# A change to a kernel

A Trainium2 kernel in raw Bass. Each change is traced through the code before it is run; then its result is given, and at the end why.

## The inputs

From the reference program:

~~~python
kernel_name = 'mk_decoder_preln_d2_seqx_r4_d52c7d'
~~~

The reference program's inputs, by name, type and shape:

~~~text
x: float32 [2, 1024, 256]
ctx_1024: float32 [2, 64, 256]
L0_attn_Wq: float32 [256, 1024]
L0_attn_Wkv: float32 [256, 2048]
L0_attn_Wo: float32 [1024, 256]
L0_attn_bo: float32 [256]
L0_attn_rel_emb: float32 [32, 16]
L0_xattn_Wq: float32 [256, 512]
L0_xattn_Wk: float32 [256, 512]
L0_xattn_Wv: float32 [256, 512]
L0_xattn_Wo: float32 [512, 256]
L0_xattn_bo: float32 [256]
L0_ffn_norm_weight: float32 [256]
L0_ffn_gate_weight: bfloat16 [8, 256]
L0_ffn_gate_bias: bfloat16 [8]
L0_ffn_mlp1_weight: bfloat16 [8, 512, 256]
L0_ffn_mlp1_bias: bfloat16 [8, 512]
L0_ffn_mlp2_weight: bfloat16 [8, 256, 256]
L0_ffn_mlp2_bias: bfloat16 [8, 256]
L1_attn_la_wqs: float32 [16, 256, 64]
L1_attn_la_wks: float32 [16, 256, 64]
L1_attn_la_wvs: float32 [16, 256, 64]
L1_attn_la_pw: float32 [1024, 256]
L1_attn_la_pb: float32 [256]
L1_attn_la_g: float32 [256]
L1_attn_la_b: float32 [256]
L1_attn_lf_w1: float32 [256, 1024]
L1_attn_lf_b1: float32 [1024]
L1_attn_lf_w2: float32 [1024, 256]
L1_attn_lf_b2: float32 [256]
L1_attn_lf_g: float32 [256]
L1_attn_lf_b: float32 [256]
L1_attn_sa_wqs: float32 [16, 256, 64]
L1_attn_sa_wks: float32 [16, 256, 64]
L1_attn_sa_wvs: float32 [16, 256, 64]
L1_attn_sa_pw: float32 [1024, 256]
L1_attn_sa_pb: float32 [256]
L1_attn_sa_g: float32 [256]
L1_attn_sa_b: float32 [256]
L1_attn_pf_w1: float32 [256, 1024]
L1_attn_pf_b1: float32 [1024]
L1_attn_pf_w2: float32 [1024, 256]
L1_attn_pf_b2: float32 [256]
L1_attn_pf_g: float32 [256]
L1_attn_pf_b: float32 [256]
L1_xattn_W_qa: float32 [8, 256, 256]
L1_xattn_b_qa: float32 [8, 256]
L1_xattn_W_ka: float32 [8, 256, 256]
L1_xattn_b_ka: float32 [8, 256]
L1_xattn_W_va: float32 [8, 256, 256]
L1_xattn_b_va: float32 [8, 256]
L1_xattn_W_qt: float32 [8, 256, 256]
L1_xattn_b_qt: float32 [8, 256]
L1_xattn_W_kt: float32 [8, 256, 256]
L1_xattn_b_kt: float32 [8, 256]
L1_xattn_W_vt: float32 [8, 256, 256]
L1_xattn_b_vt: float32 [8, 256]
L1_xattn_W_o: float32 [8, 256, 256]
L1_xattn_b_o: float32 [8, 256]
L1_xattn_W_ffn: float32 [8, 256, 256]
L1_xattn_b_ffn: float32 [8, 256]
L1_xattn_gamma: float32 [8, 256]
L1_xattn_beta: float32 [8, 256]
L1_xattn_gating_factor: float32 [8]
L1_ffn_Wg: float32 [256, 8]
L1_ffn_A: float32 [8, 256, 16]
L1_ffn_B: float32 [8, 16, 256]
~~~

## The kernel

This version passes the check below. Parts that the changes do not touch are left out, as marked.

~~~python
import math
from contextlib import ExitStack
import numpy as np
import concourse.bass as bass
from concourse import mybir
F32 = mybir.dt.float32
F32R = mybir.dt.float32r
BF16 = mybir.dt.bfloat16
ALU = mybir.AluOpType
ACT = mybir.ActivationFunctionType
AX = mybir.AxisListType
P = 128
D = 256
KC = D // P
B, T = 2, 1024
N = B * T
# ... lines 17 to 20 left out
CP = PT * P
NP = N // CP
BP = T // CP
EPS = 1e-5
H0, DH = 16, 64
HP = H0 // 2
# ... lines 27 to 29 left out
E0, I0 = 8, 256
LIMIT, ALPHA = 7.0, 1.702
SEG = 32
FF = 1024
# ... lines 34 to 36 left out
STRIP = T + T - P
HUGE = 3.0e38
class Signals:
# ... lines 40 to 45 left out
    def reserve(self, names):
        for name in names.split():
# ... lines 48 to 99 left out
def norm_buffers(sb, name, tiles=PT):
# ... lines 101 to 139 left out
def part_projected(pe, sig, banks, stage, s, weight, cols, count):
    for u in range(count // 2):
        bank = banks.take(pe, stage, s * (count // 2) + u)
        for i in range(2):
            m = 2 * u + i
            for k in range(KC):
                last = pe.matmul(bank[:, i * CP:(i + 1) * CP], weight[:, k, m * P:(m + 1) * P], cols[:, k, :],
                                 start=k == 0, stop=k == KC - 1)
        last.then_inc(sig(f"{stage}_ps"), 1)
def part_rows(pe, sig, banks, stage, n, cols, weight, pieces, width=D):
    bank = banks.take(pe, stage, n)
    for t in range(PT):
        for k in range(pieces):
            last = pe.matmul(bank[:, t * D:t * D + width], cols[:, k, t * P:(t + 1) * P], weight[:, k, :],
# ... lines 154 to 157 left out
def split_projected(pe, sig, banks, stage, s, weight, cols, count, parts=None):
    terms = passes(KC)
    for u in parts or range(count // 2):
        bank = banks.take(pe, stage, s * (count // 2) + u)
        for i in range(2):
            m = 2 * u + i
            for n, (wp, cp, k) in enumerate(terms):
                last = pe.matmul(bank[:, i * CP:(i + 1) * CP], weight[:, wp, k, m * P:(m + 1) * P], cols[:, cp, k, :],
                                 start=n == 0, stop=n == len(terms) - 1)
        last.then_inc(sig(f"{stage}_ps"), 1)
def split_rows(pe, sig, banks, stage, n, cols, weight, pieces):
    terms = passes(pieces)
    bank = banks.take(pe, stage, n)
    for t in range(PT):
        for i, (wp, cp, k) in enumerate(terms):
            last = pe.matmul(bank[:, t * D:(t + 1) * D], cols[:, cp, k, t * P:(t + 1) * P], weight[:, wp, k, :],
# ... lines 174 to 216 left out
def prepare(nc, A, S, K, psum, hT, raw, W):
    ident, identb, mhalf = K["ident"], K["identb"], K["mhalf"]
    with ExitStack() as ctx:
        sig = Signals(nc, "s")
        def sb(name, shape, dt=F32):
            return ctx.enter_context(nc.sbuf_tensor(f"s_{name}", shape, dt))
        x, h = sb("x", [P, NCH, NT, D]), sb("h", [P, NCH, NT, D])
        norms = [norm_buffers(sb, f"n{c}", NT) for c in range(NCH)]
        emb, hot, table = sb("emb", [BUCKETS, H0]), sb("hot", [BUCKETS, 2 * T]), sb("table", [H0, 2 * T])
        ctxT, pe_, hc = sb("ctxT", [P, KC, P]), sb("pe", [P, KC, NKEY]), sb("hc", [P, KC, P])
        wk, wv = sb("wk", [P, KC, 512]), sb("wv", [P, KC, 512])
        kb, vrow = sb("kb", [P, B * WIN, 4, 2 * WK]), sb("vrow", [P, 512])
# ... lines 229 to 234 left out
        ek = sb("ek", [P, B, 2, KC, 4 * NKEY])
        ev = sb("ev", [P, B, D])
# ... lines 237 to 239 left out
        with nc.Block() as block:
            @block.sync
            def _(sp):
# ... lines 243 to 247 left out
                for wn in range(B * WIN):
                    sp.dma_start(S["vb"][wn, :, :], zero[:, :]).then_inc(sig("st_zero"), 16)
                sp.wait_ge(sig("st_zero"), 16 * B * WIN)
                sp.wait_ge(sig("bv_out"), 1)
                for hd in range(XH):
                    dst = S["vb"].rearrange("w (h k) n -> h w k n", h=XH)[hd, :, :, hd * DH:(hd + 1) * DH]
                    sp.dma_start(dst, vrow[:, hd * DH:(hd + 1) * DH]).then_inc(sig("st"), 16)
# ... lines 255 to 264 left out
            def _(g):
# ... lines 266 to 273 left out
                for b in range(B):
# ... lines 275 to 281 left out
            def _(a):
# ... lines 283 to 286 left out
                for dst, src in ((ctxT[:, :, :], A["ctxT"]), (pe_[:, :, :], A["posT"]),
                                 (wk[:, :, :], A["b_wk"]), (wv[:, :, :], A["b_wv"])):
# ... lines 289 to 292 left out
                a.dma_start(raw[:, :, :].rearrange("p k n -> p (k n)"), A["a_wqkv"][0, :, :]).then_inc(sig("ld_raw"), 16)
                for c in range(4):
                    a.wait_ge(sig("table_ps"), c + 1)
                    a.activation(table[:, c * 512:(c + 1) * 512], psum[0:H0, c, :], ACT.Copy).then_inc(sig("table_out"), 1)
# ... lines 297 to 300 left out
                for hd in range(2):
                    for hp in range(4):
                        keys = psum[hd * DH:(hd + 1) * DH, 4, hp * P:(hp + 1) * P].rearrange("p (w k) -> p w k", k=WK)
                        last = a.activation(kb[hd * DH:(hd + 1) * DH, :, hp, hd * WK:(hd + 1) * WK], keys, ACT.Copy)
                    last.then_inc(sig("kb_out"), 1)
                a.wait_ge(sig("ld_raw"), 16)
                a.activation(W[:, 0, :, :], raw[:, :, :], ACT.Copy).then_inc(sig("w_hi"), 1)
                for u, (c, k) in enumerate(units):
                    a.wait_ge(sig("hT_ps"), u + 1)
                    a.activation(hT[0][:, k, c * CH:(c + 1) * CH], psum[:, empty[u][0], :], ACT.Copy).then_inc(sig("hT_hi"), 1)
            @block.tensor
            def _(pe):
                pe.wait_ge(sig("ld_table"), 32)
                for c in range(4):
                    pe.matmul(psum[0:H0, c, :], emb[:, :], hot[:, c * 512:(c + 1) * 512],
                              start=True, stop=True).then_inc(sig("table_ps"), 1)
                pe.wait_ge(sig("hc"), B)
                for hp in range(4):
                    for k in range(KC):
                        last = pe.matmul(psum[:, 4, hp * P:(hp + 1) * P], wk[:, k, hp * P:(hp + 1) * P], hc[:, k, :],
                                         start=k == 0, stop=k == KC - 1)
                last.then_inc(sig("bk_ps"), 1)
                for k in range(KC):
                    last = pe.matmul(psum[:, 5, :], hc[:, k, :], wv[:, k, :], start=k == 0, stop=k == KC - 1)
# ... lines 325 to 335 left out
                for s in range(2):
                    for b in range(B):
# ... lines 338 to 351 left out
            def _(v):
# ... lines 353 to 360 left out
                v.tensor_copy(identb[:, :], ident[:, :])
                v.wait_ge(sig("bv_ps"), 1)
                v.tensor_copy(vrow[:, :], psum[:, 5, :]).then_inc(sig("bv_out"), 1)
                v.wait_ge(sig("gate"), 1)
                v.wait_ge(sig("zeroed"), 3)
                chain(v.tensor_scalar(gate[:, :], gate[:, :], EHD ** -0.5, None, ALU.mult))
                for s in range(2):
                    v.wait_ge(sig("ek_ps"), s + 1)
                    for m in range(KC):
                        i = 2 * s + m
                        for sw, dst in ((0, t1), (1, t2)):
                            chain(v.scalar_tensor_tensor(dst[:, i, :], psum[:, 6 + s, (sw * KC + m) * P:(sw * KC + m + 1) * P],
                                                         be[:, 2 * s + sw, m:m + 1], cs[:, sw, :], ALU.add, ALU.mult))
                        chain(v.tensor_tensor(t1[:, i, :], t1[:, i, :], t2[:, i, :], ALU.add))
                        chain(v.tensor_scalar(t1[:, i, :], t1[:, i, :], gate[:, 0:1] if s else EHD ** -0.5, None, ALU.mult))
                    for hd in range(4):
                        rows = slice(hd * EHD, (hd + 1) * EHD)
                        for b in range(B):
                            last = v.tensor_copy(ek[rows, b, s, :, hd * NKEY:(hd + 1) * NKEY],
                                                 t1[rows, 2 * s:2 * s + 2, b * NKEY:(b + 1) * NKEY])
                        last.then_inc(sig("ek_out"), 1)
                v.wait_ge(sig("ev_ps"), 1)
                v.tensor_tensor(ev[:, :, :], psum[:, 0, :].rearrange("p (b n) -> p b n", b=B),
                                over_tiles(bev[:, :], B), ALU.add).then_inc(sig("ev_out"), 1)
                v.wait_ge(sig("w_hi"), 1)
                v.tensor_tensor(W[:, 1, :, :], raw[:, :, :], W[:, 0, :, :].bitcast(F32), ALU.subtract)
                for u, (c, k) in enumerate(units):
                    v.wait_ge(sig("hT_hi"), u + 1)
                    cols = slice(c * CH, (c + 1) * CH)
                    v.tensor_tensor(hT[1][:, k, cols], psum[:, empty[u][0], :], hT[0][:, k, cols].bitcast(F32), ALU.subtract)
        return [sig]
def self_attention(nc, A, S, K, psum, early):
    ident = K["ident"]
    with ExitStack() as ctx:
        def sb(name, shape, dt=F32, lies=None):
            if lies is not None:
                move_on(nc, ctx, f"a_{name}", lies)
# ... lines 398 to 408 stand in the diff
        sm = sb("sm", [P, RING, T])
        mn, rsum = sb("mn", [P, SUMS]), sb("rsum", [P, SUMS])
        pT = sb("pT", [P, 2, 2, KT, GQ])
        o = sb("o", [P, 2, GQ])
        blocks = [(pair, b) for pair in range(HP) for b in range(B)]
        tiles = [(pair, b, qt) for pair, b in blocks for qt in range(KT)]
        NI, NG = len(tiles), len(tiles) // 2
        parts = [("k", 0), ("k", 1), ("q", 0), ("q", 1)] + [("v", c) for c in range(KT // 2)]
        NU = len(parts)
        ACT_V = NU - 4
        units = [(pair, b, what, c) for pair, b in blocks for what, c in parts]
        bank_p, bank_o = psum[:, 7, :], psum[:, 6, :]
        def unit_bank(u):
            return psum[:, u, :] if u < NU else bank_p
        def scores_banks(hl):
            return psum[:, 2 * hl:2 * hl + 2, :]
        def probs(st, j):
            n, hl = st // 2, st % 2
            qt = tiles[n][2]
            return pT[:, n // 2 % 2, hl, 4 * j:4 * j + 4, (qt % 2) * P:(qt % 2 + 1) * P]
        sig = Signals(nc, "a")
        with nc.Block() as block:
            @block.sync
            def _(sp):
                def load_strips(pair):
                    for hl in range(2):
                        row = S["table"][pair * 2 + hl:pair * 2 + hl + 1, :]
                        sp.dma_start(strip[:, pair % 2, hl, :],
                                     bass.AP(row.tensor, row.offset, [[1, P], [1, STRIP]])).then_inc(sig(f"ld_strip{pair % 2}"), 16)
                def load_raw(pair):
                    sp.dma_start(raws[pair % 2][:, :, :].rearrange("p k n -> p (k n)"),
                                 A["a_wqkv"][pair, :, :]).then_inc(sig(f"ld_raw{pair % 2}"), 16)
                load_strips(0)
                load_raw(1)
                load_strips(1)
                for g in range(NG):
                    pair, b, qt = tiles[2 * g]
                    sp.wait_ge(sig("o_out"), g + 1)
                    sp.dma_start(S["oT"][pair, :, b * T + qt * P:b * T + qt * P + GQ], o[:, g % 2, :]).then_inc(sig(f"st{g % 2}"), 16)
                    if g % 8 == 2 and pair + 2 < HP:
                        sp.wait_ge(sig("w_lo"), pair + 1)
                        load_raw(pair + 2)
                    if g % 8 == 7 and pair + 2 < HP:
# ... lines 452 to 461 left out
            def _(pe):
                def scores(n):
# ... lines 464 to 469 left out
                    for c in range(2):
                        k = slice(c * CH, (c + 1) * CH)
                        for i, (qq, kk) in enumerate(((QH, KH), (QL, KH), (QH, KL))):
                            for hl in range(2):
                                rows = slice(hl * DH, (hl + 1) * DH)
# ... lines 475 to 488 left out
                def values(g, half):
# ... lines 490 to 496 left out
                    for kt in range(half * KT // 2, (half + 1) * KT // 2):
                        for hl in range(2):
                            rows = slice(hl * DH, (hl + 1) * DH)
# ... lines 500 to 503 left out
                def project(u):
                    pair, b, what, c = units[u]
                    bank, W = unit_bank(u), Ws[pair % 2]
# ... lines 507 to 511 left out
                    tok = slice(b * T + c * CH, b * T + (c + 1) * CH)
                    if what in "qk":
                        col = slice(0, P) if what == "q" else slice(P, 2 * P)
                        for i, (ws, hs, k) in enumerate(terms):
                            last = pe.matmul(bank, W[:, ws, k, col], hT[hs][:, k, tok], start=i == 0, stop=i == len(terms) - 1)
                    else:
                        for t in range(2):
                            tile = slice(b * T + (2 * c + t) * P, b * T + (2 * c + t + 1) * P)
                            for k in range(KC):
                                pe.matmul(bank[:, t * 2 * P:(t + 1) * 2 * P].rearrange("p (s n) -> p s n", s=2), hT[0][:, k, tile],
                                          W[:, :, k, 2 * P:3 * P], start=k == 0, stop=False)
                            for k in range(KC):
                                last = pe.matmul(bank[:, t * 2 * P:t * 2 * P + P], hT[1][:, k, tile], W[:, 0, k, 2 * P:3 * P],
# ... lines 525 to 541 left out
            def _(a):
# ... lines 543 to 557 left out
                def project(u):
# ... lines 559 to 561 left out
                    if what == "k":
                        if u % NU == 0 and u >= 2 * NU:
                            a.wait_ge(sig("scores"), 2 * KT * (u // NU - 1))
                        last = a.activation(KH[:, b, c * CH:(c + 1) * CH], bank, ACT.Copy)
                    elif what == "q":
                        last = a.activation(QH[:, b, (1 - c) * CH:(2 - c) * CH], bank[:, ::-1], ACT.Copy, scale=-DH ** -0.5)
# ... lines 568 to 572 left out
                def split(pair):
# ... lines 574 to 576 left out
                    a.activation(Ws[pair % 2][:, 0, :, :], raws[pair % 2][:, :, :], ACT.Copy).then_inc(sig("w_hi"), 1)
# ... lines 578 to 581 left out
                for n in range(NI):
# ... lines 583 to 592 left out
                    if n % (2 * KT) == 2 and n // (2 * KT) + 1 < HP:
                        split(n // (2 * KT) + 1)
# ... lines 595 to 597 left out
            def _(g):
                def scaled(st):
                    at = st % SUMS
                    g.wait_ge(sig("inverse"), st + 1)
                    g.tensor_tensor(sm[:, st % RING, :], sm[:, st % RING, :], rsum[:, at:at + 1].broadcast_to([P, T]),
# ... lines 603 to 609 left out
            def _(v):
                def biased(st):
# ... lines 612 to 619 left out
                    v.tensor_tensor_reduce(out=sm[:, st % RING, :], in0=scores_banks(hl).rearrange("p c n -> p (c n)"),
                                           in1=strip[:, pair % 2, hl, qt * P:qt * P + T],
# ... lines 622 to 630 left out
                def project(u):
# ... lines 632 to 634 left out
                    if what == "k":
                        tok = slice(c * CH, (c + 1) * CH)
                        last = v.tensor_tensor(KL[:, b, tok], bank, KH[:, b, tok].bitcast(F32), ALU.subtract)
                    elif what == "q":
                        tok = slice((1 - c) * CH, (2 - c) * CH)
                        last = v.scalar_tensor_tensor(QL[:, b, tok], bank[:, ::-1], -DH ** -0.5, QH[:, b, tok].bitcast(F32),
# ... lines 641 to 645 left out
                def split(pair):
                    v.wait_ge(sig("w_hi"), pair)
                    v.tensor_tensor(Ws[pair % 2][:, 1, :, :], raws[pair % 2][:, :, :], Ws[pair % 2][:, 0, :, :].bitcast(F32),
# ... lines 649 to 654 left out
                for n in range(NI):
# ... lines 656 to 665 left out
                    if n % (2 * KT) == 3 and n // (2 * KT) + 1 < HP:
                        split(n // (2 * KT) + 1)
# ... lines 668 to 676 left out
def mixture_rows(A, S, slots, s):
    oT, x, kb, vb = slots[s % 2]
    tok = slice(s * CP, (s + 1) * CP)
    return [(oT[:, :, :], S["oT"][:, :, tok].rearrange("h p n -> p h n")),
# ... lines 681 to 683 left out
LINE = 128
def past_to(at, lies):
    return at + (lies - at) % LINE
def move_on(nc, ctx, name, lies):
    skip = (lies - nc.sbuf_base) % LINE
    if skip:
        ctx.enter_context(nc.sbuf_tensor(f"{name}_lies", [P, skip // 4], F32))
def mixture_slot(nc, ctx, r):
    return [ctx.enter_context(nc.sbuf_tensor(f"b_{name}_in{r}", shape, F32))
            for name, shape in (("oT", [P, HP, CP]), ("x", [P, PT, D]), ("kb", [P, 4 * 2 * WK]), ("vb", [P, 512]))]
def mixture_early(nc, ctx, A, S):
    def sb(name, shape, dt=F32):
        return ctx.enter_context(nc.sbuf_tensor(f"b_{name}", shape, dt))
    early = {"have": Signals(nc, "bw"), "nw": sb("nw", [P, D]), "gw": sb("gw", [P, KC, E0], BF16), "gb": sb("gb", [P, E0], BF16),
             "wo": sb("wo", [P, HP, D]), "wo_at": nc.sbuf_base - HP * D * 4, "slot": mixture_slot(nc, ctx, 0),
             "bo_a": sb("bo_a", [P, D]), "bo_b": sb("bo_b", [P, D]),
             "bwq": sb("wq", [P, KC, 512]), "bwq_at": nc.sbuf_base - KC * 512 * 4, "bwo": sb("bwo", [P, 4, D])}
    early["weights"] = [("wo", early["wo"][:, :, :], A["a_wo"]), ("bias", early["bo_a"][:, :], A["a_bo"]),
                        ("bias", early["bo_b"][:, :], A["b_bo"]), ("wq", early["bwq"][:, :, :], A["b_wq"]),
                        ("bwo", early["bwo"][:, :, :], A["b_wo"]), ("gate", early["nw"][:, :], A["m_nw"]),
                        ("gate", early["gw"][:, :, :], A["m_gw"]), ("gate", early["gb"][:, :], A["m_gb"])]
    early["rows"] = mixture_rows(A, S, [early["slot"]], 0)
    return early
def cross_and_mixture(nc, ctx, A, S, K, psum, early, old):
    ident, identb, mhalf, rev = K["ident"], K["identb"], K["mhalf"], K["rev"]
    sig, have = Signals(nc, "b"), early["have"]
    sig.reserve("ay_out ay_ps bT_hi bT_out bT_ps b_exp b_inv b_probs bn_eps bn_h bn_rstd bn_stats bn_var bp_out bp_ps bq_out bq_ps "
                "br_out br_ps bs_out bs_ps bv_hi bv_out bv_ps by_out by_ps ld0 ld1 m2_out m2_ps mT_out mT_ps m_act m_combine m_exp "
                "m_gap m_hi m_lo m_ms m_normed m_out m_rms m_ss mb_out mb_ps mc_out mc_ps mg_out mg_ps mn_eps mn_h mn_rstd "
                "mn_stats mn_var ones st0 st1 ug_out ug_ps ul_out ul_ps v_chain w_hi w_lo wide x1_bo x3 x_bo")
    have.reserve("rows0 rows1 w1 w2b")
    def sb(name, shape, dt=F32, lies=None):
        if lies is not None:
            move_on(nc, ctx, f"b_{name}", lies)
        return ctx.enter_context(nc.sbuf_tensor(f"b_{name}", shape, dt))
    wo, bwq, bwo, bo_a, bo_b, nw, gw, gb = (early[n] for n in ("wo", "bwq", "bwo", "bo_a", "bo_b", "nw", "gw", "gb"))
    w2b = sb("w2b", [P, E0, KC, D], BF16)
# ... lines 721 to 736 stand in the diff
    b2b, b2 = sb("b2b", [E0, D], BF16), sb("b2", [E0, D])
    XR = 3
    x2, x3 = sb("x2", [P, XR, PT, D]), sb("x3", [P, 2, PT, D])
    bn, mn = norm_buffers(sb, "bn"), norm_buffers(sb, "mn")
    mx = sb("mx", [P, G])
    xc, nr, nT = sb("xc", [P, 2, PT, D], BF16), sb("nr", [P, PT, D], BF16), sb("nT", [P, 2, KC, CP], BF16)
    ss, junk = sb("ss", [P, PT]), sb("junk", [P, PT, D])
    lg, comb = sb("lg", [P, PT, E0], BF16), sb("comb", [P, 2, PT, E0])
    lgf = sb("lgf", [P, PT, E0])
    two = top_two_buffers(sb, "top")
    cT = sb("cT", [E0, 2, CP])
# ... lines 748 to 754 stand in the diff
    def order(s):
        every = [("up", s - 2, 0), ("up", s - 2, 1), ("up", s - 2, 2), ("ay", s, 0), ("mb", s - 2, 0),
                 ("down", s - 2, 0), ("up", s - 2, 3), ("mT", s - 1, 0), ("down", s - 2, 1), ("bT", s, 0),
                 ("up", s - 2, 4), ("mg", s - 1, 0), ("bq", s, 0), ("down", s - 2, 2), ("bs", s, 0), ("up", s - 2, 5),
                 ("down", s - 2, 3), ("down", s - 2, 4), ("bp", s, 0), ("up", s - 2, 6), ("mc", s - 1, 0),
                 ("up", s - 2, 7), ("bv", s, 0), ("down", s - 2, 5), ("by", s, 0), ("down", s - 2, 6),
                 ("down", s - 2, 7)]
        if s == NP:
            every = [("up", s - 2, 0), ("up", s - 2, 1), ("up", s - 2, 2), ("next", 0, "columns"), ("mb", s - 2, 0),
                     ("mT", s - 1, 0), ("down", s - 2, 0), ("up", s - 2, 3), ("down", s - 2, 1), ("next", 0, "q0"),
                     ("up", s - 2, 4), ("mg", s - 1, 0), ("down", s - 2, 2), ("next", 0, "q1"), ("up", s - 2, 5),
                     ("down", s - 2, 3), ("next", 0, "q2"), ("down", s - 2, 4), ("up", s - 2, 6), ("mc", s - 1, 0),
                     ("up", s - 2, 7), ("down", s - 2, 5), ("next", 0, "q3"), ("down", s - 2, 6), ("down", s - 2, 7)]
        if s == NP + 1:
            every = [("up", s - 2, n) for n in range(4)] + [("mb", s - 2, 0)]
            for n in range(4):
                every += [("down", s - 2, n), ("up", s - 2, n + 4)]
                if n in (0, 2):
                    every += [("next", 0, f"k{n // 2}")]
            every += [("down", s - 2, 4), ("next", 0, "k2"), ("down", s - 2, 5), ("next", 0, "k3"), ("down", s - 2, 6),
                      ("down", s - 2, 7)]
        return [(stage, p, n) for stage, p, n in every if 0 <= p < NP]
    every_step = range(NP + 2)
    turns = Turns(psum)
    following = Signals(nc, "g")
    units = []
    for s in every_step:
        for stage, p, n in order(s):
            if stage == "next":
                units += [(following, "dT" if n == "columns" else "d" + n[0], 0 if n == "columns" else int(n[1]))]
            elif stage == "up":
                units += [(sig, "ug", p * E0 + n), (sig, "ul", p * E0 + n)]
            elif stage == "down":
                units += [(sig, "m2", p * E0 + n)]
            elif stage in ("bq", "bv"):
                units += [(sig, stage, 2 * p + i) for i in range(2)]
            else:
# ... lines 792 to 802 left out
    weights = [("w2b", w2b[:, :, :, :], A["m_w2"]), ("w2b", b1b[:, :, :, :], A["m_b1"]), ("w2b", b2b[:, :], A["m_b2"]),
               ("w1", w1[:, :, :], A["m_w1"])]
    def sync(sp, then):
# ... lines 806 to 810 left out
        def store(s):
# ... lines 812 to 815 left out
            grid = S["x3p"].rearrange("(b i s t l) d -> b s l i t d", b=B, i=SEG, s=BP, t=PT)
# ... lines 817 to 839 left out
    def tensor(pe, then):
        def attention(stage, s):
            r = s % 2
            if stage == "ay":
                loaded(pe, s)
                pe.wait_ge(have("wo"), 16)
                part_rows(pe, sig, banks, "ay", s, slots[r][0], wo, HP)
# ... lines 847 to 849 left out
            elif stage == "bq":
                pe.wait_ge(sig("bT_out"), s + 1)
                pe.wait_ge(sig("w_lo"), 1)
                split_projected(pe, sig, banks, "bq", s, bwq2, hT, 4)
            elif stage == "bs":
                pe.wait_ge(sig("bq_out"), 2 * (s + 1))
                bank = banks.take(pe, "bs", s)
                for t in range(PT):
                    for m in range(4):
                        cols = slice(t * P + m * 2 * WK, t * P + (m + 1) * 2 * WK)
                        last = pe.matmul(bank[:, cols], qT[:, m, t * P:(t + 1) * P],
# ... lines 861 to 877 left out
            elif stage == "by":
                pe.wait_ge(sig("bv_out"), 2 * (s + 1))
                pe.wait_ge(sig("w_lo"), 2)
                split_rows(pe, sig, banks, "by", s, bo, bwo2, 4)
# ... lines 882 to 907 left out
        def up(s, e):
            pe.wait_ge(have("w1"), 16)
            pe.wait_ge(sig("ones"), 4)
            pe.wait_ge(sig("br_out"), 1)
            for part, stage in enumerate(("ug", "ul")):
                bank = banks.take(pe, stage, s * E0 + e)
                for m in range(KC):
                    at = e * 2 * I0 + part * I0 + m * P
                    half = bank[:, m * CP:(m + 1) * CP]
                    for k in range(KC):
                        last = pe.matmul(half, w1[:, k, at:at + P], nT[:, s % 2, k, :],
# ... lines 919 to 922 left out
        def down(s, e):
# ... lines 924 to 926 left out
            parts = [(half, k) for half in (act_hi, act_lo) for k in range(KC)]
            for t in range(PT):
                for i, (half, k) in enumerate(parts):
                    last = pe.matmul(bank[:, t * D:(t + 1) * D], half[:, e % 2, k, t * P:(t + 1) * P], w2[:, e, k, :],
# ... lines 931 to 947 left out
    def scalar(a, then):
        load_weights(a, have, weights)
        for name, raw, both in split:
            a.wait_ge(have(name), 16)
            a.activation(both[:, 0, :, :], raw[:, :, :], ACT.Copy).then_inc(sig("w_hi"), 1)
# ... lines 953 to 961 left out
        def high(s, e):
# ... lines 963 to 966 left out
            a.activation(act_hi[:, e % 2, :, :], act[:, e % 2, :, :], ACT.Copy).then_inc(sig("m_hi"), 1)
# ... lines 968 to 972 left out
        for s in every_step:
# ... lines 974 to 1009 left out
            if front:
                a.wait_ge(sig("bT_ps"), s + 1)
                a.activation(hT[:, 0, :, :], halves(banks("bT", s)), ACT.Copy).then_inc(sig("bT_hi"), 1)
# ... lines 1013 to 1015 left out
            if front:
                for u in range(2):
                    a.wait_ge(sig("bq_ps"), 2 * s + u + 1)
                    a.activation(qT[:, 2 * u:2 * u + 2, :], halves(banks("bq", 2 * s + u)), ACT.Copy,
                                 scale=DH ** -0.5).then_inc(sig("bq_out"), 1)
# ... lines 1021 to 1052 left out
            if front:
                for u in range(2):
                    a.wait_ge(sig("bv_ps"), 2 * s + u + 1)
                    a.activation(bo[:, 0, 2 * u:2 * u + 2, :], halves(banks("bv", 2 * s + u)), ACT.Copy).then_inc(sig("bv_hi"), 1)
# ... lines 1057 to 1061 left out
    def gpsimd(g, then):
        def low(s, e):
            n = s * E0 + e
            g.wait_ge(sig("m_hi"), n + 1)
            g.tensor_tensor(act_lo[:, e % 2, :, :], act[:, e % 2, :, :], act_hi[:, e % 2, :, :].bitcast(F32),
# ... lines 1067 to 1113 left out
    def vector(v, then):
        chain = Chain(v, sig("v_chain"))
        def low_part(i):
            name, raw, both = split[i]
            v.wait_ge(sig("w_hi"), i + 1)
            v.tensor_tensor(both[:, 1, :, :], raw[:, :, :], both[:, 0, :, :].bitcast(F32), ALU.subtract).then_inc(sig("w_lo"), 1)
        def low_columns(s):
# ... lines 1121 to 1123 left out
            v.tensor_tensor(hT[:, 1, :, :], halves(banks("bT", s)), hT[:, 0, :, :].bitcast(F32),
                            ALU.subtract).then_inc(sig("bT_out"), 1)
        def low_outputs(s):
            for u in range(2):
# ... lines 1128 to 1130 left out
                v.tensor_tensor(bo[:, 1, 2 * u:2 * u + 2, :], halves(banks("bv", 2 * s + u)),
                                bo[:, 0, 2 * u:2 * u + 2, :].bitcast(F32), ALU.subtract).then_inc(sig("bv_out"), 1)
# ... lines 1133 to 1162 left out
        for s in every_step:
# ... lines 1164 to 1303 left out
            if s == 0:
                v.wait_ge(have("w2b"), 16 * 3)
                v.tensor_copy(b2[:, :], b2b[:, :])
                v.tensor_copy(b1[:, :, :], b1b[:, :, 0, :])
                v.tensor_copy(b1l[:, :].rearrange("p (e k) -> p e k", e=E0), b1b[:, :, 1, :])
                v.tensor_copy(w2[:, :, :, :], w2b[:, :, :, :]).then_inc(sig("wide"), 1)
                v.memset(b1r[:, :], 0.0).then_inc(sig("ones"), 1)
                v.tensor_copy(pick[:, :, :], ident[:, 0:NB].rearrange("p (n o) -> p n o", o=1).broadcast_to([P, NB, CP])).then_inc(sig("ones"), 1)
                v.wait_ge(sig("ones"), 2)
                v.memset(b1r[ONE:ONE + 1, :], 1.0).then_inc(sig("ones"), 1)
                v.memset(pick[ONE:ONE + 1, :, :], 1.0).then_inc(sig("ones"), 1)
                v.wait_ge(sig("wide"), 1)
                v.wait_ge(have("gate"), 16 * 3)
            if back:
                weighted(q, 6)
                weighted(q, 7)
                summed(q)
            if middle:
                v.wait_ge(sig("m_combine"), s)
    return {"signals": [sig, have], "where": where, "following": following, "turns": turns, "sync": sync, "tensor": tensor,
            "scalar": scalar, "gpsimd": gpsimd, "vector": vector}
def group_attentions(nc, A, S, K, psum, before):
    ident, mhalf, eye = K["ident"], K["mhalf"], K["eye"]
    NG = 2 * NP
    def local(s):
        return s < NP
    def phase(s):
        return s // NP
    sig, have = before["following"], Signals(nc, "gw")
    sig.reserve("a1 a1_b2 dT_hi dT_out dT_ps d_exp d_inv d_probs d_scaled d_turned dk_out dk_ps dl_eps dl_h dl_rstd dl_stats "
                "dl_var dn_eps dn_h dn_rstd dn_stats dn_var do_hi do_out do_ps dq_out dq_ps ds_out ds_ps dv_out dv_ps dy_out dy_ps "
                "e_pb f1_out f1_ps fT_hi fT_out fT_ps fn_eps fn_h fn_rstd fn_stats fn_var fy_out fy_ps g_chain h1_hi h1_lo ld_e0 "
                "ld_e1 ld_res0 ld_res1 ld_x0 ld_x1 result st v_chain w_hi w_lo")
    have.reserve("b1 pw rows0 rows1 vec w1 w2 wk wq wv")
    room, where = before["where"], {}
    def over(holder, name, shape, dt=F32, lies=None):
        where[name] = room[holder] = room[holder] if lies is None else past_to(room[holder], lies)
        room[holder] += (math.prod(shape[1:]) * 4 + 31) // 32 * 32
        return nc.alloc_sbuf_tensor_at(f"g_{name}", shape, dt, offset=where[name])
    def weight(holder, name, pieces, width, lies):
# ... lines 1344 to 1362 stand in the diff
    vec = over("free", "vec", [P, 2, 6, D])
    b1 = over("free", "b1", [P, 2, FF // P])
    mx = over("free", "mx", [P, 2, H0])
    def stores(s):
        return 16 * (P // SEG * min(s, NP) + max(s - NP, 0))
    whole_h1 = (z, hid)
    names = [name for name, _, _ in split]
    WQ, WK_, WV, PW, W1, W2 = range(len(split))
    def whole(i):
        return split[i][2][:, :, :]
    def ready(s, i):
        return len(split) * phase(s) + i + 1
    dl, dn, fn = (norm_buffers(lambda name, shape: over("free", name, shape), n) for n in ("dl", "dn", "fn"))
    units = []
    for s in range(NG):
        back = s > 0
        if back:
            units += [("dq", 4 * s + 2), ("dq", 4 * s + 3), ("dy", s - 1)]
            units += [("dk", 4 * s + i) for i in range(4)]
        units += [("dv", 4 * s), ("dv", 4 * s + 1), ("ds", 4 * s), ("ds", 4 * s + 1), ("dv", 4 * s + 2), ("dv", 4 * s + 3)]
        if back:
            units += [("fT", s - 1)]
        units += [("ds", 4 * s + 2), ("ds", 4 * s + 3)]
        if s + 1 < NG:
            units += [("dT", s + 1)]
        if back:
            units += [("f1", 4 * (s - 1) + i) for i in range(4)]
        units += [("do", 4 * s + i) for i in range(4)]
        if s + 1 < NG:
            units += [("dq", 4 * s + 4), ("dq", 4 * s + 5)]
        if back:
            units += [("fy", s - 1)]
    turns = before["turns"]
    turns.add(sig, units, range(8))
    banks = turns.of(sig)
    def grouped(columns, g):
        return columns.rearrange("p m (t g q) -> p t m g q", t=PT, q=SEG)[:, :, :, g, :]
    def output(s, g):
        return banks("do", 4 * s + g).rearrange("p (t m q) -> p t m q", t=PT, m=HP)
# ... lines 1402 to 1412 left out
    def load_first(sp):
        for s in range(2):
            load_rows(sp, have, s, [rows_in(s)])
        sp.dma_start(whole(WQ), A["la_wq"]).then_inc(have("wq"), 16)
# ... lines 1417 to 1425 left out
    def sync(sp, then):
# ... lines 1427 to 1446 left out
        def store(s):
            at = s % NP * CP
            sp.wait_ge(sig("result"), s + 1)
            if local(s):
                grid = S["a2p"].rearrange("(b i s t l) d -> b s l i t d", b=B, i=SEG, s=BP, t=PT)
# ... lines 1452 to 1482 left out
    def queries(pe, s, units):
        pe.wait_ge(sig("dT_out"), s + 1)
        pe.wait_ge(sig("w_lo"), ready(s, WQ))
        split_projected(pe, sig, banks, "dq", s, wq, eT, HP, units)
    def keys_of(pe, s, units):
        pe.wait_ge(sig("w_lo"), ready(s, WK_))
        split_projected(pe, sig, banks, "dk", s, wk, eT, HP, units)
# ... lines 1490 to 1496 left out
    def tensor(pe, then):
        def scores(s, t):
            for par in range(2):
                bank = banks.take(pe, "ds", 4 * s + 2 * t + par)
                half_rows = slice(par * DH, (par + 1) * DH)
                for m in range(HP):
                    for q in range(P // SEG):
                        tok = slice(t * P + q * SEG, t * P + (q + 1) * SEG)
                        last = pe.matmul(bank[q * SEG:(q + 1) * SEG, m * SEG:(m + 1) * SEG],
                                         qT[half_rows, m, tok], kT[half_rows, m, tok], start=True, stop=True)
                last.then_inc(sig("ds_ps"), 1)
        def values(s, t):
# ... lines 1509 to 1513 left out
            for m in range(HP):
                for par in range(2):
                    for g in range(P // SEG):
                        part = slice(g * SEG, (g + 1) * SEG)
                        last = pe.matmul(banks("do", 4 * s + g)[par * DH:(par + 1) * DH, (t * HP + m) * SEG:(t * HP + m + 1) * SEG],
                                         val[part, t, (2 * m + par) * DH:(2 * m + par + 1) * DH],
                                         prT[part, t, par * HP + m, :], start=True, stop=True)
                        if t == PT - 1 and m == HP - 1 and par == 1:
                            last.then_inc(sig("do_ps"), 1)
        def own_values(s, t):
            pe.wait_ge(sig("w_lo"), ready(s, WV))
            for n in range(2):
                bank = banks.take(pe, "dv", 4 * s + 2 * t + n)
                terms = passes(KC)
                for i, (we, ce, k) in enumerate(terms):
                    last = pe.matmul(bank, eT[:, ce, k, t * P:(t + 1) * P], wv[:, we, k, n * 512:(n + 1) * 512],
                                     start=i == 0, stop=i == len(terms) - 1)
                last.then_inc(sig("dv_ps"), 1)
        for s in range(NG + 1):
# ... lines 1533 to 1535 left out
            if back:
                pe.wait_ge(sig("do_out"), 4 * s)
                pe.wait_ge(sig("w_lo"), ready(s - 1, PW))
                split_rows(pe, sig, banks, "dy", s - 1, oT, pw, HP)
# ... lines 1540 to 1556 left out
            if back:
                pe.wait_ge(sig("fT_out"), s)
                pe.wait_ge(sig("w_lo"), ready(s - 1, W1))
                split_projected(pe, sig, banks, "f1", s - 1, w1, zT, FH)
# ... lines 1561 to 1567 left out
            if back:
                pe.wait_ge(sig("h1_lo"), 4 * s)
                pe.wait_ge(sig("w_lo"), ready(s - 1, W2))
                split_rows(pe, sig, banks, "fy", s - 1, h1, w2, FH)
    def high_part(a, ph, i):
        a.wait_ge(have(names[i]), 16 * (ph + 1))
        a.activation(split[i][1][:, 0, :, :], whole(i), ACT.Copy).then_inc(sig("w_hi"), 1)
    def high_columns(a, s):
# ... lines 1576 to 1578 left out
        a.activation(eT[:, 0, :, :], halves(banks("dT", s)), ACT.Copy).then_inc(sig("dT_hi"), 1)
    def scaled_queries(a, s, units):
        for u in units:
# ... lines 1582 to 1584 left out
            a.activation(qT[:, 2 * u:2 * u + 2, :], halves(banks("dq", 4 * s + u)), ACT.Copy,
                         scale=DH ** -0.5).then_inc(sig("dq_out"), 1)
    def scalar(a, then):
# ... lines 1588 to 1590 left out
        for s in range(NG + 1):
# ... lines 1592 to 1611 left out
            if back:
# ... lines 1613 to 1615 left out
                a.activation(zT[:, 0, :, :], halves(banks("fT", s - 1)), ACT.Copy).then_inc(sig("fT_hi"), 1)
# ... lines 1617 to 1622 left out
            if back:
# ... lines 1624 to 1627 left out
                for u in range(4):
# ... lines 1629 to 1637 left out
                    a.activation(h1[:, 0, 2 * u:2 * u + 2, :], whole_h1[u % 2][:, :, :], ACT.Copy).then_inc(sig("h1_hi"), 1)
# ... lines 1639 to 1646 left out
            if front:
                if back:
                    a.wait_ge(sig("dy_ps"), s)
                for i in range(4):
                    a.wait_ge(sig("do_ps"), 4 * s + i + 1)
                    a.activation(grouped(oT[:, 0, :, :], i), output(s, i), ACT.Copy).then_inc(sig("do_hi"), 1)
# ... lines 1653 to 1657 left out
    def gpsimd(g, then):
# ... lines 1659 to 1681 left out
        for s in range(NG + 1):
# ... lines 1683 to 1694 left out
            if front:
                for t in range(PT):
# ... lines 1697 to 1701 left out
                    g.tensor_tensor(pr[:, t, :, :], pr[:, t, :, :], over_tiles(eye[:, :], H0),
# ... lines 1703 to 1729 left out
    def low_part(v, ph, i):
        v.wait_ge(sig("w_hi"), len(split) * ph + i + 1)
        v.tensor_tensor(split[i][1][:, 1, :, :], whole(i), split[i][1][:, 0, :, :].bitcast(F32),
# ... lines 1733 to 1737 left out
    def vector(v, then):
        chain = Chain(v, sig("v_chain"))
        def shifted(s, t):
            if s:
                v.wait_ge(sig("d_turned"), PT * (s - 1) + t + 1)
            for par in range(2):
                n = 4 * s + 2 * t + par
                v.wait_ge(sig("ds_ps"), n + 1)
                sc = banks("ds", n)[:, 0:HP * SEG].rearrange("p (m k) -> p m k", k=SEG)
                heads = slice(par * HP, (par + 1) * HP)
# ... lines 1748 to 1759 left out
        def outputs(s, which):
            for i in which:
                v.wait_ge(sig("do_hi"), 4 * s + i + 1)
                v.tensor_tensor(grouped(oT[:, 1, :, :], i), output(s, i), grouped(oT[:, 0, :, :].bitcast(F32), i),
                                ALU.subtract).then_inc(sig("do_out"), 1)
        def low_hidden(s, us):
            for u in us:
                n = 4 * s + u
                v.wait_ge(sig("h1_hi"), n + 1)
                v.tensor_tensor(h1[:, 1, 2 * u:2 * u + 2, :], whole_h1[u % 2][:, :, :], h1[:, 0, 2 * u:2 * u + 2, :].bitcast(F32),
# ... lines 1770 to 1780 left out
        for s in range(NG + 1):
# ... lines 1782 to 1816 left out
            if back:
                low_columns(v, "fT", s - 1, zT)
# ... lines 1819 to 1822 left out
            if s + 1 < NG:
                low_columns(v, "dT", s + 1, eT)
# ... lines 1825 to 1855 left out
    return {"load_first": load_first, "load_projections": load_projections, "load_rest": load_rest, "first_units": first_units,
# ... lines 1857 to 1859 left out
            "low_part": lambda v, i: low_part(v, 0, i), "low_columns": lambda v: low_columns(v, "dT", 0, eT),
            "first_keys": lambda v, units: keys(v, 0, units), "free": room["attended"],
            "signals": [sig, have], "sig": sig, "where": where, "turns": turns, "tiles": NG, "sync": sync, "tensor": tensor,
            "scalar": scalar, "gpsimd": gpsimd, "vector": vector}
def context_and_low_rank(nc, A, S, K, psum, out, before, stored):
# ... lines 1865 to 1867 left out
    def over(holder, name, shape, dt=F32):
        made = nc.alloc_sbuf_tensor_at(f"e_{name}", shape, dt, offset=where[holder])
        where[holder] += (math.prod(shape[1:]) * 4 + 31) // 32 * 32
        return made
    def sb(name, shape, dt=F32):
        return over("free", name, shape, dt)
    wq, cs = over("wq", "wq", [P, 4, KC, D]), over("wq", "cs", [P, 2, T])
    x = over("wk", "x", [P, NP, PT, D])
    wq2 = over("wv", "wq2", [P, 4, 2, KC, D], F32R)
    hT = over("eT", "hT", [P, 2, KC, CP], F32R)
    qT = over("qT", "qT", [P, 2, 2, KC, CP])
    ek, ev = over("kT", "ek", [P, B, 2, KC, 4 * NKEY]), over("pw", "ev", [P, B, D])
    pr = over("val", "pr", [P, PT, EH, P])
    turned = over("pr", "turned", [P, 2, KC, CP])
    HR = 3
    h = over("e", "h", [P, HR, PT, D])
    pT = over("pw", "pT", [P, EH, CP])
    vec, bias = over("pw", "vec", [P, 4, D]), over("pw", "bias", [P, 2, D], F32R)
    wf = over("w1", "wf", [P, KC, D])
    fw, fb = over("w1", "fw", [P, KC, E0 * R + E0]), over("w1", "fb", [P, 1, D])
    y, f = (over("w1", n, [P, PT, D]) for n in ("y", "f"))
    gT, fT = (over("w1", n, [P, KC, CP]) for n in ("gT", "fT"))
    oT = over("w1", "oT", [P, KC, CP])
    x5, o = over("w2", "x5", [P, 2, PT, D]), over("w2", "o", [P, 2, PT, D])
    wo = over("w2", "wo", [P, KC, D])
    hw, hwT = over("w2", "hw", [P, PT, E0 * R]), over("w2", "hwT", [P, 1, CP])
# ... lines 1894 to 1902 left out
    def order(s):
        every = [("es", s, n) for n in range(NU)] + [
            ("gT", s - 1, 0), ("eT", s + 1, 0), ("ep", s, 0), ("ew", s - 1, 0), ("ep", s, 1), ("eq", s + 1, 0),
# ... lines 1906 to 1914 left out
    per = {"eq": 4, "es": NU, "ep": NU, "eo": KC}
# ... lines 1916 to 1918 left out
    turns.add(sig, [("eT", 0)] + [("eq", i) for i in range(4)] + [("gb", 0)], range(8))
# ... lines 1920 to 1928 left out
    def load(sp, count):
        sp.wait_ge(past("dq_ps"), 4 * NG)
        sp.dma_start(wq[:, :, :, :], A["e_wq"]).then_inc(have("wq"), 16)
# ... lines 1932 to 1963 left out
    def attention(pe, stage, s, i):
        n = s * per.get(stage, 1) + i
        if stage == "eT":
            pe.wait_ge(sig("en_h"), PT * (s + 1))
            part_columns(pe, sig, banks, "eT", s, h[:, s % HR, :, :], ident)
        elif stage == "eq":
# ... lines 1970 to 1973 left out
            for m in range(KC):
                for j, (wp, cp, k) in enumerate(terms):
                    last = pe.matmul(bank[:, m * CP:(m + 1) * CP], wq2[:, i, wp, k, m * P:(m + 1) * P], hT[:, cp, k, :],
                                     start=j == 0, stop=j == len(terms) - 1)
            last.then_inc(sig("eq_ps"), 1)
        elif stage == "es":
# ... lines 1980 to 1983 left out
            for kind in range(2):
                last = pe.matmul(bank[:, :, kind * NKEY:(kind + 1) * NKEY], qT[:, s % 2, kind, m, t * P:(t + 1) * P],
# ... lines 1986 to 2003 left out
    def biased_rows(pe, stage, s, cols, weight, row):
        bank = banks.take(pe, stage, s)
        for t in range(PT):
            pe.matmul(bank[:, t * D:(t + 1) * D], mean[:, :], bias[:, row, :], start=True, stop=False)
            for k in range(KC):
                last = pe.matmul(bank[:, t * D:(t + 1) * D], cols[:, k, t * P:(t + 1) * P], weight[:, k, :],
# ... lines 2010 to 2018 left out
    def behind(pe, stage, s):
        if stage == "ey":
# ... lines 2021 to 2023 left out
            biased_rows(pe, "ey", s, oT, wo, 0)
# ... lines 2025 to 2047 left out
    def first_queries(pe):
        attention(pe, "eT", 0, 0)
# ... lines 2050 to 2055 left out
    def tensor(pe):
        for s in every_step:
            for stage, p, n in order(s):
                if (stage, p) == ("es", 0):
                    continue
                if stage in ("eT", "eq", "es", "ep", "eo"):
# ... lines 2062 to 2064 left out
    def high_parts(a):
        a.wait_ge(have("wq"), 16)
        a.wait_ge(past("dv_ps"), 4 * NG)
        for i in range(4):
            a.activation(wq2[:, i, 0, :, :], wq[:, i, :, :], ACT.Copy).then_inc(sig("w_hi"), 1)
    def high_columns(a, s):
# ... lines 2071 to 2073 left out
        a.activation(hT[:, 0, :, :], halves(banks("eT", s)), ACT.Copy).then_inc(sig("eT_hi"), 1)
# ... lines 2075 to 2084 left out
    def scalar(a):
# ... lines 2086 to 2125 left out
        for s in every_step:
# ... lines 2127 to 2148 left out
            if front:
                if back:
                    a.wait_ge(sig("ey_ps"), s)
                for m in range(KC):
                    a.wait_ge(sig("eo_ps"), KC * s + m + 1)
                    a.activation(oT[:, m, :], banks("eo", KC * s + m)[:, 0:CP], ACT.Copy).then_inc(sig("eo_out"), 1)
# ... lines 2155 to 2160 left out
    def queries(g, s, kind):
        g.wait_ge(sig("eq_out"), 4 * s + 2 * (kind + 1))
        g.tensor_tensor(qT[:, s % 2, kind, :, :], qT[:, s % 2, kind, :, :], turned[:, kind, :, :], ALU.add).then_inc(sig("e_q"), 1)
# ... lines 2164 to 2199 left out
    def rotated(v, s, i):
# ... lines 2201 to 2206 left out
        dst = turned[:, kind, :, :] if sw else qT[:, s % 2, kind, :, :]
# ... lines 2208 to 2211 left out
    def low_part(v, i):
        v.wait_ge(sig("w_hi"), i + 1)
        v.tensor_tensor(wq2[:, i, 1, :, :], wq[:, i, :, :], wq2[:, i, 0, :, :].bitcast(F32),
                        ALU.subtract).then_inc(sig("w_lo"), 1)
    def low_columns(v, s):
        v.wait_ge(sig("eT_hi"), s + 1)
        v.tensor_tensor(hT[:, 1, :, :], halves(banks("eT", s)), hT[:, 0, :, :].bitcast(F32),
# ... lines 2219 to 2397 left out
def program(nc, A, out):
    def scratch(name, shape, dt=F32):
        return nc.dram_tensor(name, shape, dt, kind="Internal").ap()
    S = {"table": scratch("table", [H0, 2 * T]),
         "kb": scratch("kb", [B * WIN, P, 4 * 2 * WK]), "vb": scratch("vb", [B * WIN, P, 512]),
         "ek": scratch("ek", [B, P, 2 * KC * 4 * NKEY]), "ev": scratch("ev", [B, P, D]),
         "oT": scratch("oT", [HP, P, N]), "x3": scratch("x3", [N, D]), "x3p": scratch("x3p", [N, D]),
# ... lines 2405 to 2421 left out
def _buckets():
    n = -np.arange(T - 1, -T, -1)
# ... lines 2424 to 2429 left out
def _tables():
    f32 = np.float32
    hot = np.zeros((BUCKETS, 2 * T), f32)
    hot[_buckets(), np.arange(2 * T - 1)] = -1.0
# ... lines 2434 to 2444 left out
    n = np.arange(T)
    strided = n % SEG * SEG + n // SEG
    return {"hot": hot, "posT": _pieces(sinus.T), "e_kcs": rotary(np.tile(np.arange(NKEY), B)), "e_cs": rotary(strided),
# ... lines 2448 to 2453 left out
def _layout(i):
    e = 3
    x = i["x"]
    ctxT = _pieces(i["ctx_1024"].reshape(B * NKEY, D).T)
    wq, wkv = i["L0_attn_Wq"], i["L0_attn_Wkv"]
    heads = [w.reshape(KC, P, HP, P).transpose(2, 1, 0, 3) for w in (wq, wkv[:, :H0 * DH], wkv[:, H0 * DH:])]
    swap = np.arange(D) ^ 1
    def turned(names):
        ws, bs = [], []
        for n in names:
            w, b = i[f"L1_xattn_W_{n}"][e], i[f"L1_xattn_b_{n}"][e]
            ws += [_pieces(w.T), _pieces(w[swap].T)]
            bs += [b.reshape(KC, P).T, b[swap].reshape(KC, P).T]
# ... lines 2467 to 2470 left out
    A = {
        "x": x.reshape(N, D), "x_rev": x[:, ::-1].reshape(N, D), "rel_emb": i["L0_attn_rel_emb"],
        "a_wqkv": np.stack(heads, 3).reshape(HP, P, KC * 3 * P), "a_wo": _pieces(i["L0_attn_Wo"]),
# ... lines 2474 to 2476 left out
        "m_nw": _rows(i["L0_ffn_norm_weight"])[:, 0], "m_gw": _pieces(i["L0_ffn_gate_weight"].T),
# ... lines 2478 to 2482 left out
        "e_wv": np.stack([_pieces(xw["W_va"].T), _pieces(xw["W_vt"].T)], 1),
        "e_bv": np.concatenate([np.broadcast_to(xw[n], (NKEY, D)) for n in ("b_va", "b_vt")]),
        "e_gate": np.broadcast_to(i["L1_xattn_gating_factor"][e:e + 1], (P, 1)),
        "e_wo": _pieces(xw["W_o"].T), "e_wf": _pieces(xw["W_ffn"].T),
# ... lines 2487 to 2490 left out
    for ph, ff in (("la", "lf"), ("sa", "pf")):
        w = {n: i[f"L1_attn_{ph}_{n}"] for n in ("wqs", "wks", "wvs", "pw", "pb", "g", "b")}
        f = {n: i[f"L1_attn_{ff}_{n}"] for n in ("w1", "b1", "w2", "b2", "g", "b")}
        for n in "qkv":
            A[f"{ph}_w{n}"] = _pieces(w[f"w{n}s"].transpose(1, 0, 2).reshape(D, H0 * DH))
        A.update({f"{ph}_pw": _pieces(w["pw"]), f"{ph}_w1": _pieces(f["w1"]), f"{ph}_w2": _pieces(f["w2"]),
                  f"{ph}_b1": f["b1"].reshape(FF // P, P).T,
                  f"{ph}_vec": _rows(w["pb"], w["g"], w["b"], f["b2"], f["g"], f["b"])})
    return A
def kernel(**inputs):
# ... lines 2501 to 2508 left out
    out = nc.dram_tensor("out", (B, T, D), F32, kind="ExternalOutput").ap()
    program(nc, A, out)
    return run_bass_kernel_spmd(nc, [arrays], core_ids=[0]).results[0]["out"]
~~~

## The check

Each version is built for the chip and then run in the instruction-level simulator with its race detector on. The run must end, and the outputs must be finite and agree with the reference within bounds. A version can fail by a data race, a semaphore race, a deadlock, NaN or inf, wrong values, a read of memory that it has not written, or a refusal by the build. The simulator fills memory that was never written with NaN and refuses most reads of bytes that still belong to an earlier tile.

## Change 1, to the kernel above

~~~diff
--- before.py
+++ after.py
@@ -398,11 +398,11 @@
             return ctx.enter_context(nc.sbuf_tensor(f"a_{name}", shape, dt))
         hT = [sb("hT_hi", [P, KC, N], F32R), sb("hT_lo", [P, KC, N], F32R)]
         raws = [sb(f"raw{r}", [P, KC, 3 * P]) for r in range(2)]
-        Ws = [sb(f"W{r}", [P, 2, KC, 3 * P], F32R, lies=64 * r) for r in range(2)]
+        Ws = [sb(f"W{r}", [P, 2, KC, 3 * P], F32R, lies=32) for r in range(2)]
         old = prepare(nc, A, S, K, psum, hT, raws[0], Ws[0])
         KT = T // P
         GQ = 2 * P
-        QH, QL, KH, KL = (sb(n, [P, B, T], F32R, lies) for n, lies in (("QH", 32), ("QL", 96), ("KH", 0), ("KL", 64)))
+        QH, QL, KH, KL = (sb(n, [P, B, T], F32R, lies) for n, lies in (("QH", 32), ("QL", 32), ("KH", 96), ("KL", 96)))
         V = sb("V", [P, B, KT, P])
         strip = sb("strip", [P, 2, 2, STRIP])
         RING, SUMS = 4, 12
@@ -721,16 +721,16 @@
     where = {"attended": early["wo_at"], "raw": early["bwq_at"], "crossed": nc.sbuf_base}
     slots = [early["slot"], mixture_slot(nc, ctx, 1)]
     bwq2 = sb("wq_2", [P, 2, KC, 512], F32R, lies=32)
-    bwo2 = sb("bwo_2", [P, 2, 4, D], F32R, lies=64)
+    bwo2 = sb("bwo_2", [P, 2, 4, D], F32R)
     split = [("wq", bwq, bwq2), ("bwo", bwo, bwo2)]
     x1, h = sb("x1", [P, PT, D]), sb("h", [P, PT, D])
-    hT = sb("hT", [P, 2, KC, CP], F32R, lies=64)
-    qT, bo = sb("qT", [P, 4, CP]), sb("bo", [P, 2, 4, CP], F32R, lies=0)
+    hT = sb("hT", [P, 2, KC, CP], F32R, lies=96)
+    qT, bo = sb("qT", [P, 4, CP]), sb("bo", [P, 2, 4, CP], F32R, lies=96)
     G = PT * XH
     pr, pT = sb("pr", [P, G, WK]), sb("pT", [P, CP])
     where["mixed"] = nc.sbuf_base
     w1 = sb("w1", [P, KC, E0 * 2 * I0], BF16)
-    w2 = sb("w2", [P, E0, KC, D], F32R, lies=0)
+    w2 = sb("w2", [P, E0, KC, D], F32R, lies=96)
     b1b, b1 = sb("b1b", [P, E0, 2, KC], BF16), sb("b1", [P, E0, KC])
     NB, ONE = E0 * KC, 32
     b1l, b1r, pick = sb("b1l", [P, NB]), sb("b1r", [P, P], BF16), sb("pick", [P, NB, CP], BF16)
@@ -748,7 +748,7 @@
     ER = 3
     lin, gs = (sb(n, [P, ER, KC, CP]) for n in ("lin", "gs"))
     act = sb("act", [P, 2, KC, CP])
-    act_hi, act_lo = (sb(n, [P, 2, KC, CP], F32R, lies=0) for n in ("act_hi", "act_lo"))
+    act_hi, act_lo = (sb(n, [P, 2, KC, CP], F32R, lies=32) for n in ("act_hi", "act_lo"))
     acc, accb = sb("acc", [P, PT, D]), sb("accb", [P, PT, D], BF16)
     mo = sb("mo", [P, PT, D], BF16)
     where["free"] = nc.sbuf_base
@@ -1344,19 +1344,19 @@
         both = over(holder, name, [P, 2, pieces, width], F32R, lies)
         return name, both, nc.alloc_sbuf_tensor_at(f"g_{name}_raw", [P, pieces, width], F32, offset=where[name] + pieces * width * 4)
     FH = FF // P
-    split = [weight("raw", "wq", KC, H0 * DH, 32), weight("crossed", "wk", KC, H0 * DH, 64), weight("attended", "wv", KC, H0 * DH, 32)]
-    eT = over("attended", "eT", [P, 2, KC, CP], F32R, lies=0)
+    split = [weight("raw", "wq", KC, H0 * DH, 96), weight("crossed", "wk", KC, H0 * DH, 96), weight("attended", "wv", KC, H0 * DH, 32)]
+    eT = over("attended", "eT", [P, 2, KC, CP], F32R, lies=32)
     qT, kT = over("crossed", "qT", [P, HP, CP]), over("crossed", "kT", [P, HP, CP])
     val = over("crossed", "val", [P, PT, H0 * DH])
     pr = over("crossed", "pr", [P, 2, H0, SEG])
     e = over("crossed", "e", [P, 2, PT, D])
     prT = over("mixed", "prT", [P, PT, H0, SEG])
-    oT = over("mixed", "oT", [P, 2, HP, CP], F32R, lies=64)
-    zT = over("mixed", "zT", [P, 2, KC, CP], F32R, lies=64)
+    oT = over("mixed", "oT", [P, 2, HP, CP], F32R, lies=96)
+    zT = over("mixed", "zT", [P, 2, KC, CP], F32R, lies=96)
     late = over("mixed", "late", [P, 4, PT * D])
     z, zb, w, hid = (late[:, i, :].rearrange("p (t d) -> p t d", t=PT) for i in range(4))
-    h1 = over("mixed", "h1", [P, 2, FH, CP], F32R, lies=64)
-    split += [weight("mixed", "pw", HP, D, 64), weight("mixed", "w1", KC, FF, 96), weight("mixed", "w2", FF // P, D, 96)]
+    h1 = over("mixed", "h1", [P, 2, FH, CP], F32R, lies=96)
+    split += [weight("mixed", "pw", HP, D, 32), weight("mixed", "w1", KC, FF, 32), weight("mixed", "w2", FF // P, D, 32)]
     wq, wk, wv, pw, w1, w2 = (both for _, both, _ in split)
     room["free"] = max(room["free"], room["mixed"])
     x, eb = (over("free", n, [P, 2, PT, D]) for n in ("x", "eb"))
~~~

### Trace

**Step 1. Diff by hunk.**
- Attention: `Ws` goes from `lies` 0/64 to 32/32. `QH, QL, KH, KL` go from 32/96/0/64 to 32/32/96/96.
- Mixture: `bwo2` loses its `lies`. `hT` goes 64 to 96, `bo` 0 to 96, `w2` 0 to 96.
- Mixture tail: `act_hi, act_lo` go 0 to 32.
- Group: `wq` 32 to 96, `wk` 64 to 96, `eT` 0 to 32, `oT`/`zT`/`h1` 64 to 96, `pw` 64 to 32, `w1`/`w2` 96 to 32. `wv` stays 32.

No semaphore, shape, bank, index or instruction changes. Only start addresses move.

**Step 2. What `lies` does.** `move_on` allocates `skip = (lies - nc.sbuf_base) % LINE` bytes of padding. `past_to` advances a holder cursor by the same rule. Bases come in 32-byte units (the holder cursors because `over` rounds with `(… + 31) // 32 * 32`), and all `lies` are multiples of 32. Every start stays 4-byte aligned, so F32R operands are legal. `skip // 4` is whole. The pad name `a_{name}_lies` stays unique per buffer, and `bwo2` with `lies=None` takes the plain path.

**Step 3. Attention stack.** `W0` holds 2·2·384·4 = 6144 B, which is 48·128. `QH` and the others hold 2·1024·4 = 8192 B. Old pads after `W0` were 64 (`W1`), 96 (`QH`), 64 (`QL`), 32 (`KH`), 64 (`KL`), or 320 B. New pads are 0, 0, 0, 64, 0, or 64 B. The pad before `W0` changes by +32, or by −96 when the base sits at 64 or 96. The total shrinks by at least 224 B. `prepare` still receives `hT`, `raws[0]`, `Ws[0]` below its own stack. `QH` and later are allocated after it returns and lie over its temporaries, as before, with its `nc.Block()` closed between. The allocator keeps them disjoint from `Ws`.

**Step 4. Do the stack-allocated mixture buffers collide?** They come from `nc.sbuf_tensor`, so they are disjoint from each other. Taking PT = 2 (from the `psum` widths and `CP = PT * P`), XH = 8, WK = 16: `slot` is 8192 + 2048 + 512 + 2048 = 12800 B = 100·128. From `bwq2` at residue 32, old pads were `bwo2` 32, `hT` 0, `bo` 64, `w2` 0. New pads are 0, 64, 0, 0. `mixed` lies 32 B lower, at residue 96 instead of 0, and `w2` still follows `w1` without a pad.

**Step 5. `act_hi`.** Its cursor is 32 B lower than before. If the old residue was X, the old pad was (−X) mod 128 and the new one (64 − X) mod 128. X = 0 or 96 gives an end 32 B higher. X = 32 or 64 gives an end 96 B lower. The capacity total cannot be formed because buffers in between are left out. Growth is at most 32 B.

**Step 6. The hand-placed overlays carry the risk. `crossed` into `mixed`?** `wk` 16384, `qT` 8192, `kT` 8192, `val` 8192, `pr` 4096, `e` 4096: 49152 B plus a skip of at most 96. The room below `mixed` is 12800 + 8192 + 8192 + 4096 + 4096 + 4096 + 8192 + 1024 + 1024 = 51712 B plus pads. That leaves about 2560 B, so early `kT` or `qT` writes cannot reach `w1` or `w2` of the running mixture.

**Step 7. `attended` into `raw`?** `wv` 16384 and `eT` 4096 make 20480 B. From `wo_at` to `bwq_at`: 8192 + 12800 + 1024 + 1024 = 23040 B = 180·128. `wv` ends at residue 32, so `eT` with `lies=32` needs no pad where 96 was used. The remaining `free` room handed on by `"free": room["attended"]` grows by 96 B.

**Step 8. `raw` into `crossed`?** The span from `bwq_at` is `bwq` 4096, `bwo` 4096, `w2b` 8·2·256·2 = 8192, or 16384 B exactly. Group `wq` also takes 16384 B, so any skip pushes its tail into `crossed`. Let a be the residue of `bwq_at`; `crossed` has the same residue. New `wq` and `wk` both skip (96 − a) mod 128, so `wq` ends exactly where `wk` starts, for every a. They never overlap.

**Step 9. Can the tail of `wq` hit slot 1 while it is live?** The raw half is DMAed into the upper 8192 B, ending at `crossed` + skip. Slot 1's `oT` starts at `crossed`. `load_first` shows no wait beside `sp.dma_start(whole(WQ), …)`, and its caller is left out. The skip therefore matters. The old one was (32 − a) mod 128, the new one (96 − a) mod 128. At a = 96 the tail shrinks from 64 B to 0. At a = 64 it falls from 96 to 32. At a = 32 it would grow from 0 to 64, and at a = 0 from 32 to 96, over bytes of the same `oT` tensor already overlaid before. Early buffers contribute `nw` 1024, `gw` 32 and `gb` 16 rounded to 32, that is residue 64. Among the K constants, a `[P, 1]`-like `mhalf` would add 32 while the identities add multiples of 128. That points to a = 96 and an exact fit, though the allocations are not printed.

**Step 10. `mixed` chain.** `prT` 4096, then `oT` at 96 with no pad, `zT` 4096, `late` 8192, `h1` 16384 at 96 with no pad, `pw` at 32 with 64, `w1` and `w2` with none. The old chain had 64 before `oT` and 32 before `w1`. The end lies 64 B lower, and `room["free"] = max(...)` keeps `x` and `eb` above it. The raw views use `where[name] + pieces * width * 4`, and `where[name]` is set after `past_to`, so they move with their buffers.

**Step 11. Context stage.** It allocates through `where[holder]` without `lies`. `wq` 8192 + `cs` 8192 fill 16384 exactly, `x` 16384 fills `wk`, and `wq2` 16384 fills `wv`. `hT` 4096 fills `eT`, and `qT` 8192 fills `qT`. Starts follow the moved buffers and sizes are unchanged, so no holder overruns because of the change.

**Step 12. Forecast.** Numbers, waits and accumulation are untouched, so wrong values or deadlock have no source. The riskiest new access is the DMA into `wq`'s raw half. `over`'s cursor and the shared residue with `wk` keep it off `wk`, while its reach into slot 1 likely shrinks to nothing. The residual risks are a = 32 or 0 with an early load, and 32 B of extra space. A pass is expected.

Verdict before the run: it passes the check (chance of passing: 88 in 100).

### Result

The version failed with a data race.

~~~text
RaceCondition: Single-core race (core 0)
WRITE(g_wq_raw_11825) without proper synchronization with prior op WRITE(b_oT_in1) that updates b_ld1 to 144, but this WRITE only waited on b_ld1 >= 128. Both are SDMA packets (numbered per (queue, engine) ring, over the whole run, in the order their producers registered them): prior is packets on HWDGE queue of SP (qSPDynamicHW) engines 0,1,2,3,4,5,6,7,8,9,10,11,12,13,14,15 (#162 on engine 0); current is packets on HWDGE queue of SP (qSPDynamicHW) engines 0,1,2,3,4,5,6,7,8,9,10,11,12,13,14,15 (#168 on engine 0): same ring (engine 0), but no packet from #162 up to (not including) #168 carries  [cut]
Prior Instruction I-11969 :  SP DMACopy wait:S[b_bv_ps]>=12 out=[dt.float32@b_oT_in1_set:[[2048, 128], [256, 8], [1, 256]]] in=[dt.float32@oT_set+1792:[[2048, 128], [262144, 8], [1, 256]]] queue=qSPDynamicHW mode=Copy oob_is_err=True cce_op=AluOpType.bypass single_packet=False ant_dge_precooked=True  update:S[b_ld1]+=16
Current Instruction I-11979 :  SP DMACopy out=[dt.float32@g_wq_raw_11825_set:[[2048, 128], [1, 2048]]] in=[dt.float32@in_la_wq_set:[[2048, 128], [1, 2048]]] queue=qSPDynamicHW mode=Copy oob_is_err=True cce_op=AluOpType.bypass single_packet=False ant_dge_precooked=True  update:S[gw_wq]+=16
~~~

## Trying a fix

The load of `g_wq_raw` writes bytes of `b_oT_in1` while the earlier load there, which raises `b_ld1` to 144, is ordered only through 128. From `bwq_at`, `bwq`, `bwo` and `w2b` fill 4096 + 4096 + 8192 = 16384 B, where slot 1 begins; `wq` fills 16384 B too. Any skip therefore spills into `oT`. The old `lies` 32 passed and 96 races, so `bwq_at` has residue 32: the skip rose from 0 to 64. Step 9 listed that case but favoured residue 96. The setting line is `weight("raw", "wq", KC, H0 * DH, 96)`. The repair must end the raw half at slot 1's start. Restoring 32 there alone costs no space; padding before `w2b` would also separate them, but would lengthen the stack. The message is cut after "carries".

~~~diff
--- before.py
+++ after.py
@@ -1345,5 +1345,5 @@
         return name, both, nc.alloc_sbuf_tensor_at(f"g_{name}_raw", [P, pieces, width], F32, offset=where[name] + pieces * width * 4)
     FH = FF // P
-    split = [weight("raw", "wq", KC, H0 * DH, 96), weight("crossed", "wk", KC, H0 * DH, 96), weight("attended", "wv", KC, H0 * DH, 32)]
+    split = [weight("raw", "wq", KC, H0 * DH, 32), weight("crossed", "wk", KC, H0 * DH, 96), weight("attended", "wv", KC, H0 * DH, 32)]
     eT = over("attended", "eT", [P, 2, KC, CP], F32R, lies=32)
     qT, kT = over("crossed", "qT", [P, HP, CP]), over("crossed", "kT", [P, HP, CP])
~~~

With residue 32, `wq` needs no skip: its high half covers `bwq` and `bwo`, its raw half exactly `w2b`, as in the passing version. No buffer grows. `wk` still skips 64 B instead of 32, but its raw half begins inside slot 1's `x` either way, and `qT`, `kT` and `val` meet the same mixture tensors. A race among the moved `mixed` buffers, hidden by this one, remains possible because their waits are partly left out. Chance of passing: 88 in 100.

The patched version passed the check.

The run confirms that restoring `wq`'s 32 alone clears the check; no further race showed. The patched version was not run on a chip. The patch cures the fault by ending the shared bytes, adding no wait, and gives up one value of the change, `wq`'s move to 96. The residue of `bwq_at` is inferred, not printed. Another place is padding before `w2b`, as the cause says; no run tested it. The sentence that the repair "must end the raw half at slot 1's start" is too strict: a wait before the load of `wq`, for slot 1's last `oT` load and for the reads of it by `ay`, would order the shared bytes too, though no run tested that either.

## Why change 1 failed

The deciding rule stands in the message and in the Trainium skill's "DMA: Bandwidth & Descriptors": a DMA's write is not ordered after an earlier DMA's write, even on one ring, and a wait on the earlier one's completion semaphore orders them. Before the change, disjoint bytes protected these lines, not a wait. A chip would be harmed (not run): `wq` can overwrite columns that `ay` has yet to read, or the late load can spoil the weights.

The trace in hindsight. Step 9 found the exact place and then excused it. It said that at a = 32 the tail "would grow from 0 to 64", over bytes of the same `oT` tensor "already overlaid before". With a = 32 the old skip was 0, so `wq` overlaid nothing of `oT`. It then chose a = 96 from one assumed 32-byte constant, although that base was not printed.

The passing kernel argued otherwise: at a = 96 its own skip would have been 64, putting `sp.dma_start(whole(WQ), ...)`, printed with no wait beside it, over slot 1. With the 16384 B fit of step 8, skip 0 at `lies=32` was the natural reading. `bwq2` also carries `lies=32` at 12800 B, a multiple of 128, beyond `crossed`, which fits a residue of 32.

Step 12 consequently listed a = 32 as a residual risk instead of the main one. Its claims that the reach into slot 1 "likely shrinks to nothing" and that wrong values have no source are false: the reach grew from 0 to 64 B, and unordered writes there can change values. Step 8 is right that `wq` and `wk` stay apart, but that did not protect slot 1.

Step 3 has a slip that did not decide the run: the pad before `W0` goes from (0 − b) mod 128 to (32 − b) mod 128, so it falls by 96 only at base residue 32 and grows by 32 at 0, 64 and 96. Its bound of 224 B still holds.

To carry over. When an alignment shift moves a hand-placed overlay that exactly fills its hole, compute the skip for each possible base and ask which base lets the passing version fit. Any nonzero skip then lands on the neighbour, and is safe only if the accesses of both tensors to the shared bytes are ordered.
